# A change to a kernel

A Trainium2 kernel in raw Bass. Each change is traced through the code before it is run; then its result is given, and at the end why.

## The inputs

From the reference program:

~~~python
kernel_name = 'mk_sandwich_d1_jaxref_r8_7ae69b'
~~~

The reference program's inputs, by name, type and shape:

~~~text
L0_attn_x: float32 [2, 2048, 128]
L0_attn_qkv_w: float32 [128, 384]
L0_attn_qkv_b: float32 [384]
L0_attn_rq_w: float32 [128, 32]
L0_attn_rq_b: float32 [32]
L0_attn_rkv_w: float32 [128, 64]
L0_attn_rkv_b: float32 [64]
L0_attn_rout_w: float32 [32, 128]
L0_attn_rout_b: float32 [128]
L0_attn_out_w: float32 [128, 128]
L0_attn_out_b: float32 [128]
L0_attn_gl_w: float32 [8, 1]
L0_attn_gr_w: float32 [8, 1]
L0_ffn_W_router: float32 [128, 4]
L0_ffn_W1: float32 [4, 128, 512]
L0_ffn_b1: float32 [4, 512]
L0_ffn_Wo: float32 [512, 128]
L0_ffn_bo: float32 [128]
L0_ffn_ln_gamma: float32 [128]
L0_ffn_ln_beta: float32 [128]
~~~

## The kernel

This version passes the check below. Parts that the changes do not touch are left out, as marked.

~~~python
from contextlib import ExitStack
import concourse.bass as bass
from concourse import mybir
F32 = mybir.dt.float32
BF16 = mybir.dt.bfloat16
F32R = mybir.dt.float32r
ACT = mybir.ActivationFunctionType
ALU = mybir.AluOpType
AX = mybir.AxisListType
P = 128
B, S, D = 2, 2048, 128
T = B * S
NB = T // P
BB = S // P
H, HD = 16, 8
LH, LHD, LD = 4, 8, 32
NLAT = 64
LCH = S // NLAT
PC = P // LCH
E, I = 4, 512
IT = I // P
CH = 512
NCH = T // CH
CT = CH // P
RING = 8
OCT = NB // RING
LATW = PC * (RING - 1) + NLAT
SLOTS = H // 2
HALF_ROWS = P // 2
LC = 2
STORES = 16 * 3
LOADS = 13
RUNS = ((0, 3), (3, 2), (5, 1))
MROW = 6 * HD
KALL = MROW + 2
NEG = -float(2 ** 100)
SCALE = HD ** -0.5
HZ = HD + 1
# ... lines 39 to 45 stand in the diff
class Step:
    def __init__(self, i, k, period, count):
        self.i, self.k, self.period, self.count = i, k, period, count
    def __add__(self, d):
        return Step(self.i, self.k + d, self.period, self.count)
    def __sub__(self, d):
        return self + (-d)
    def mod(self, m):
        return self.k % m
    def times(self, a, b=0):
        if isinstance(self.i, int):
            return a * (self.period * self.i + self.k) + b
        return self.i * (a * self.period) + (a * self.k + b)
    def over(self, m, a=1, b=0):
        whole = a * (self.k // m) + b
        return whole if isinstance(self.i, int) else self.i * (a * self.period // m) + whole
    @property
    def live(self):
        return not isinstance(self.i, int) or 0 <= self.period * self.i + self.k < self.count
LAG = 5
class Signal:
    def __init__(self, sem, owner, per=1):
        self.sem, self.owner, self.per, self.credit = sem, owner, per, LAG * per
    def after(self, step, k=None):
        k = self.per if k is None else k
        if isinstance(step.i, int) and step.times(1) >= step.count:
            step, k = Step(0, step.count - 1, step.period, step.count), self.per
        value = step.times(self.per, k + self.credit)
        return max(value, 0) if isinstance(value, int) else value
def stand(eng, passed):
    eng.sem_inc(passed, 1)
def keep_warm(nc, bank, filler, count):
    for _ in range(count):
        nc.tensor.matmul(bank, filler[:, 0:P], filler[:], start=True, stop=True)
def open_signals(eng, name, signals):
    for sig in signals:
        if sig.owner == name:
            eng.sem_inc(sig.sem, sig.credit)
class Held:
    def __init__(self, sb, sb_attend):
        self.of_ffn(sb)
        self.of_attend(sb_attend)
    def of_attend(self, sb):
        self.wout = sb("wout", [D, D])
        self.bout = sb("bout", [P, D])
        self.minus1 = sb("minus1", [P, H])
        self.brout = sb("brout", [P, H, HZ])
        self.maskq = sb("maskq", [P, 2, 2 * P])
        self.maskk_f = sb("maskk_f", [P, 2 * P])
        self.maskk = sb("maskk", [P, 2, P], BF16)
        self.valid = sb("valid", [P, 2, OCT])
        early = sb("early", [P, 8 * CH])
        self.split = early[:, 0:6 * CH].bitcast(BF16).rearrange("p (u s a t) -> p u s a t", u=2, s=2, a=3)
        self.rqs = early[0:LD, 6 * CH:8 * CH].rearrange("p (u t) -> p u t", u=2)
        self.w1 = early[:, 0:E * I].rearrange("p (e i) -> p e i", e=E)
        self.sel_f = early[0:3 * E, E * I:E * I + E * P].rearrange("p (e q) -> p e q", e=E)
        self.b1f = early[0:3 * E, E * I + E * P:E * I + E * P + I]
        self.qst = sb("qst", [P, SLOTS, RING * P], BF16)
        self.kst = sb("kst", [P, SLOTS, RING * P], BF16)
        self.vst = sb("vst", [P, NB, H, VW])
        self.rqT = sb("rqT", [P, BB * P])
    def of_ffn(self, sb):
        self.wr = sb("wr", [D, E])
        self.w1hi = sb("w1hi", [D, E, I], F32R)
        self.w1lo = sb("w1lo", [D, E, I], F32R)
        self.wo = sb("wo", [P, IT, D])
        self.b1rest = sb("b1rest", [3 * E, I])
        self.b1rest2 = sb("b1rest2", [3 * E, I])
# ... lines 114 to 122 left out
class InputNorm:
    def __init__(self, nc, sb, sem, X, eps_col, mhalf):
        self.nc, self.X, self.eps_col, self.mhalf = nc, X, eps_col, mhalf
# ... lines 126 to 142 left out
    def deviations(self, pool, n):
        u = n.mod(2)
        pool.wait_ge(self.s_st.sem, self.s_st.after(n))
        self.nc.gpsimd.tensor_tensor(self.ve[:], self.mv[:, u, :, 1], self.eps_col[:], ALU.add)\
            .then_inc(self.s_rs.sem, 1)
        pool.wait_ge(self.s_rs.sem, self.s_rs.after(n, 1))
        self.nc.gpsimd.tensor_tensor(self.rstd[:, u], self.ve[:], self.mhalf[:], ALU.pow).then_inc(self.s_rs.sem, 1)
    def apply(self, dve, n):
        u = n.mod(2)
        dve.wait_ge(self.s_rs.sem, self.s_rs.after(n))
        for t in range(CT):
            last = self.nc.vector.tensor_scalar(self.xf[:, u, t], self.X[:, n.times(CT, t), :],
                                                self.mv[:, u, t, 0:1], self.rstd[:, u, t:t + 1],
                                                ALU.subtract, ALU.mult)
# ... lines 157 to 175 left out
def sandwich(nc, x, qkv_w, qkv_b, rq_w, rq_b, rkv_w, rkv_b, rout_w, rout_b, out_w, out_b, gl_w, gr_w,
             W_router, W1, b1, Wo, bo, ln_gamma, ln_beta,
             c_ident, c_maskq, c_maskk, c_valid, c_heads, c_latrow, c_latcol, c_inpool, c_sel, c_third, c_prio, out):
    with ExitStack() as ctx:
# ... lines 180 to 188 left out
        eps_col = sb("eps_col", [P, CT])
        eps12_col = sb("eps12_col", [P, CT])
        mhalf = sb("mhalf", [P, CT])
# ... lines 192 to 196 left out
        norm = InputNorm(nc, sb, lambda name: ctx.enter_context(nc.semaphore(name)), X, eps_col, mhalf)
# ... lines 198 to 200 left out
        held = Held(sb, lambda name, shape, dt=F32: until_attend.enter_context(nc.sbuf_tensor(name, shape, dt)))
# ... lines 202 to 209 left out
        for_attend += [(held.wout[32 * g:32 * g + 32], by_group[g]) for g in range(4)]
# ... lines 211 to 217 left out
        project(nc, x_dram, qkv_w, qkv_b, rq_w, rq_b, rkv_w, rkv_b, rout_w, rout_b, gl_w, gr_w, c_ident, c_inpool, c_heads, for_attend, held,
                ident, identb, filler, eps_col, eps12_col, mhalf, X, lat_k, lat_v, scratch, s_load, s_out)
        attend(nc, held, for_ffn, norm, ident, identb, filler, eps_col, mhalf, X, lat_k, lat_v, scratch, s_load, s_out)
        until_attend.close()
        ffn(nc, held, norm, ident, filler, eps_col, eps12_col, mhalf, X, out_dram)
def bcast_rows(ap):
    return ap.partition_broadcast(P)
def project(nc, x_dram, qkv_w, qkv_b, rq_w, rq_b, rkv_w, rkv_b, rout_w, rout_b, gl_w, gr_w, c_ident, c_inpool, c_heads, for_attend, held,
            ident, identb, filler, eps_col, eps12_col, mhalf, X, lat_k, lat_v, scratch, s_load, s_out):
    with ExitStack() as ctx:
# ... lines 228 to 366 left out
        def _(dve):
            open_signals(dve, "dve", signals)
            nc.vector.memset(filler[:], 1.0).then_inc(s_filler, 1)
            nc.vector.memset(eps_col[:], EPS).then_inc(s_consts, 1)
            nc.vector.memset(eps12_col[:], LN_EPS).then_inc(s_consts, 1)
            nc.vector.memset(mhalf[:], -0.5).then_inc(s_consts, 1)
# ... lines 373 to 387 left out
            def norm(c):
# ... lines 389 to 391 left out
                for t in range(CT):
                    last = nc.vector.tensor_scalar(xn[:, u, t, :], X[:, c.times(CT, t), :], mv[:, u, t, 0:1],
                                                   rstd[:, u, t:t + 1], ALU.subtract, ALU.mult)
                last.then_inc(s_xn.sem, 1)
            def evacuate(c):
                u = c.mod(2)
                for side, (bias, bank, ready) in enumerate(((bq, psQ, s_q), (bk, psK, s_k))):
                    dve.wait_ge(s_hi.sem, s_hi.after(c, side + 1))
                    dve.wait_ge(s_lo.sem, s_lo.after(c - 2, side + 1))
                    nc.vector.scalar_tensor_tensor(out=resid[:, u, side], in0=bank[:], scalar=bias[:, 0:1],
                                                   in1=split[:, u, side, 2 * side], op0=ALU.add,
                                                   op1=ALU.subtract).then_inc(s_res.sem, 1)
                dve.wait_ge(s_v.sem, s_v.after(c))
                nc.vector.tensor_tensor(
                    held.vst[:, c.times(CT):c.times(CT, CT), :, 0:HD], psV[:].rearrange("p (t h e) -> p t h e", t=CT, h=H),
                    bv[:].rearrange("p (h e) -> p h e", h=H).unsqueeze(1).broadcast_to([P, CT, H, HD]),
                    ALU.add).then_inc(s_vt.sem, 1)
                nc.vector.tensor_tensor(
                    held.vst[:, c.times(CT):c.times(CT, CT), :, HD], psW[:, 0:CT * H].rearrange("p (t h) -> p t h", t=CT),
                    bvg[:].unsqueeze(1).broadcast_to([P, CT, H]), ALU.add).then_inc(s_vt.sem, 1)
            def per_gate(tile, side):
                return glr[0:tile.shape[0], side].unsqueeze(1).broadcast_to([tile.shape[0], H, HD])
            def gate_of_values():
                dve.wait_ge(s_w, all_weights)
                for k, tile in enumerate((wqkv[:, 2 * D:3 * D], bv[:])):
                    nc.vector.tensor_tensor(by_gl[:, k], tile.rearrange("p (h e) -> p h e", h=H), per_gate(tile, 0),
                                            ALU.mult).then_inc(s_gl, 1)
                nc.vector.tensor_scalar(nbrq[:], brq[:], -SCALE, None, ALU.mult).then_inc(s_gl, 1)
                dve.wait_ge(s_gl, 2)
                for k, out in enumerate((wvg, bvg)):
                    nc.vector.tensor_reduce(out[:], by_gl[:, k], AX.X, ALU.add).then_inc(s_gl, 1)
                dve.wait_ge(s_gl, 5)
            def gate_of_remote():
                dve.wait_ge(s_later, 16 * len(later))
                for k, (tile, out) in enumerate(((wrout, routz), (brout_row, held.brout))):
                    rows = tile[:].rearrange("p (h e) -> p h e", h=H)
                    nc.vector.tensor_copy(out[:, :, 0:HD], rows)
                    nc.vector.scalar_tensor_tensor(out=by_gr[0:tile.shape[0], k], in0=rows, scalar=-1.0,
                                                   in1=per_gate(tile, 1), op0=ALU.mult, op1=ALU.mult).then_inc(s_gr, 1)
                dve.wait_ge(s_gr, 2)
                for k, out in enumerate((routz, held.brout)):
                    nc.vector.tensor_reduce(out[:, :, HD], by_gr[0:out.shape[0], k], AX.X, ALU.add).then_inc(s_gr, 1)
# ... lines 434 to 447 left out
            nc.vector.tensor_scalar(pooled[:], psL[:, 2 * P:2 * P + B * NLAT], 1.0 / LCH, None, ALU.mult).then_inc(s_latc, 1)
            dve.wait_ge(s_later, 16 * len(later))
            dve.wait_ge(s_lat, 2)
            nc.vector.tensor_scalar(rkT[:], psL[0:LD, 0:B * NLAT], brk[:, 0:1], None,
                                    ALU.add).then_inc(s_latc, 1)
            nc.vector.tensor_scalar(rvT[:], psL[0:LD, P:P + B * NLAT], brv[:, 0:1], None,
                                    ALU.add).then_inc(s_latc, 1)
# ... lines 455 to 458 left out
            for b in range(B):
                nc.vector.tensor_tensor(rv_half[:, b], per_head(rvT, b)[:, :, 0:HALF_LAT], rows[:, :, 0:HALF_LAT],
                                        ALU.mult)
                nc.vector.tensor_tensor(rv_bd[:, b], per_head(rvT, b), rows, ALU.mult).then_inc(s_latc, 1)
            for b in range(B):
                nc.vector.tensor_tensor(lat_k[0:LD, b].rearrange("r (h l) -> r h l", h=LH),
                                        per_head(rkT, b), rows, ALU.mult).then_inc(s_latc, 1)
# ... lines 466 to 469 left out
        def _(pool):
# ... lines 471 to 474 left out
            def deviations(c):
# ... lines 476 to 478 left out
                nc.gpsimd.tensor_tensor(var_eps[:, u], mv[:, u, :, 1], eps_col[:], ALU.add).then_inc(s_rstd.sem, 1)
                pool.wait_ge(s_rstd.sem, s_rstd.after(c, 1))
                nc.gpsimd.tensor_tensor(rstd[:, u], var_eps[:, u], mhalf[:], ALU.pow).then_inc(s_rstd.sem, 1)
# ... lines 482 to 494 left out
        def _(act):
# ... lines 496 to 499 left out
            nc.scalar.activation(warm[:], eps_col[:], ACT.Copy)
# ... lines 501 to 606 left out
def attend(nc, held, for_ffn, norm, ident, identb, filler, eps_col, mhalf, X, lat_k, lat_v, scratch, s_load, s_out):
    with ExitStack() as ctx:
# ... lines 609 to 618 left out
        wout, bout, brout, minus1 = held.wout, held.bout, held.brout, held.minus1
# ... lines 620 to 630 left out
        both = sb("both", [P, 4, 2, H, HZ])
# ... lines 632 to 643 left out
        mixedT = sb("mixedT", [P, P])
        y = sb("y", [P, 2, D])
        ystats = sb("ystats", [P, 6])
        ymv = sb("ymv", [P, 2, 2])
        yve = sb("yve", [P, 1])
        yrstd = sb("yrstd", [P, 1])
        ybias = sb("ybias", [P, 1])
# ... lines 651 to 656 left out
        psC = ps("psC", [P, 512])
        psRem = psC[:, 0:H * HZ]
# ... lines 659 to 676 left out
        s_sel = signal("s_sel", "pool", len(SELECTED))
# ... lines 678 to 681 left out
        s_local = signal("s_local", "dve")
# ... lines 683 to 696 left out
        s_mixTc = signal("s_mixTc", "act")
        s_proj = signal("s_proj", "pe")
        s_y = signal("s_y", "dve")
        s_ystats = signal("s_ystats", "dve", 2)
        s_yrstd = signal("s_yrstd", "pool", 3)
        s_yn = signal("s_yn", "act")
# ... lines 703 to 749 left out
        def _(pe):
# ... lines 751 to 759 left out
                    last = nc.tensor.matmul(bank[:, a], q, kst[rows, slot, ring(n - 1, 2)], start=True, stop=True)
                else:
                    nc.tensor.matmul(bank[:, a, 0:P], q, kst[rows, slot, ring(n - 1)], start=True, stop=True)
                    last = nc.tensor.matmul(bank[:, a, P:2 * P], q, kst[rows, slot, ring(n)], start=True, stop=True)
                if a == 1:
                    last.then_inc(s_S.sem, 1)
            def beside(bank, x, columns):
                rows = slice(x * HALF_ROWS, (x + 1) * HALF_ROWS)
                nc.tensor.matmul(bank[:, 0:columns], filler[rows, 0:P], filler[rows, 0:columns], start=True, stop=True)
            def sides_of(n):
                return (0, 1) if n.mod(BB) else (1,)
            def masked(n, g):
                return n.mod(BB) == 0 or g not in SELECTED
            def mask_t(n, g):
                sides = sides_of(n)
                pe.wait_ge(s_exp.sem, s_exp.after(n, g + 1 - 2))
                nc.tensor.matmul(psST[g % 2][:].rearrange("p a (s q) -> p a s q", s=2)[:, :, sides[0]:2], identb[:],
                                 maskk[:, sides[0]:2].unsqueeze(1).broadcast_to([P, 2, len(sides), P]),
                                 start=True, stop=False)
            def score_t(n, g, a):
                if a == 0 and not masked(n, g):
                    pe.wait_ge(s_exp.sem, s_exp.after(n, g + 1 - 2))
                unit = g ^ 1
                bank, slot = psST[g % 2], unit // 2 * 2 + a
                rows = slice(unit % 2 * HALF_ROWS, unit % 2 * HALF_ROWS + KALL)
                for side in sides_of(n):
                    last = nc.tensor.matmul(bank[:, a, side * P:(side + 1) * P],
                                            kst[rows, slot, ring(n - 1 + side)], qst[rows, slot, ring(n)],
                                            start=not masked(n, g),
                                            stop=(not masked(n, g) or (a == 1 and side == 1)))
                if a == 1:
                    last.then_inc(s_ST.sem, 1)
            def values(n, G):
                pe.wait_ge(s_exp.sem, s_exp.after(n, 2 * G + 2))
                cleared = [k + 1 for k, unit in enumerate(SELECTED) if unit // 2 == G]
                if cleared:
                    pe.wait_ge(s_sel.sem, s_sel.after(n, cleared[-1]))
                if G == 0:
                    pe.wait_ge(s_pvs.sem, s_pvs.after(n - 1))
                    if n.k == 0:
                        pe.wait_ge(s_consts, 1)
                sides = sides_of(n)
                for side in sides:
                    for t in range(4):
                        unit, a = 2 * G + t // 2, t % 2
                        last = nc.tensor.matmul(
                            psPV[32 * t:32 * t + VW, G * P:(G + 1) * P],
                            vst[:, n.k - 1 + side, SLOTS * (t // 2) + 2 * G + a, :],
                            probs[:, unit, (2 * a + side) * P:(2 * a + side + 1) * P],
                            start=(side == sides[0]), stop=(side == 1), skip_group_check=True)
                last.then_inc(s_pv.sem, 1)
            def emit(s):
                for g in range(UN):
                    if s.live and masked(s, g):
                        mask_t(s, g)
                    if (s + 2).live and g == 0 and (s + 2).mod(LC) == 0:
                        n = s + 2
                        pe.wait_ge(s_load[n.mod(RING) // LC], n.over(RING, 16 * LOADS, 16 * LOADS))
                    if s.live and g == 0:
                        pe.wait_ge(s_mrow[s.mod(2)], s.over(2, 2 * 16, 2 * 16))
                    if s.live and not (s + 2).live and g == 0:
                        pe.wait_ge(s_max.sem, s_max.after(step(0, NB - 1)))
                    for a in range(2):
                        if (s + 2).live:
                            score(s + 2, g, a)
                            if not s.live:
                                beside((psA, psC)[(g + 1) % 2], (g + 1) % 2, 2 * P)
                        if s.live:
# ... lines 828 to 833 stand in the diff
                        pe.wait_ge(s_mixTc.sem, s_mixTc.after(n - 2))
                        for f in range(lat_of(n) // HALF_LAT):
                            last = nc.tensor.transpose(psLP[:, f * P:(f + 1) * P],
                                                       lprob[:, f * P:(f + 1) * P], ident[:])
                        last.then_inc(s_lpT.sem, 1)
                    if g == 1 and (s - 1).live:
                        values(s - 1, 3)
                    if g == 2 and (s - 1).live:
                        n = s - 1
                        pe.wait_ge(s_lpTc.sem, s_lpTc.after(n))
                        pe.wait_ge(s_y.sem, s_y.after(n - 2))
                        parts = (0, 1) if lat_of(n) == NLAT else (2,)
                        for f, part in enumerate(parts):
                            last = nc.tensor.matmul(psRem, lprobT[:, f, :], lat_v[:, n.k // BB, part, :],
                                                    start=(f == 0), stop=(part == parts[-1]))
                        last.then_inc(s_rem.sem, 1)
                    if g == 2 and s.live:
                        pe.wait_ge(s_lexp.sem, s_lexp.after(s - 1))
                        stand(pe, s_pass_pe)
                        nc.tensor.matmul(psA[:, 0:LH * lat_of(s)], rqT[:, s.mod(BB) * P:(s.mod(BB) + 1) * P],
                                         lat_k[:, s.k // BB].rearrange("r (h l) -> r h l", h=LH)[:, :, 0:lat_of(s)],
                                         start=True, stop=True).then_inc(s_lsc.sem, 1)
                    if g == 3 and (s + 1).live:
                        n = s + 1
                        pe.wait_ge(s_neg.sem, s_neg.after(n))
                        pe.wait_ge(s_lpTc.sem, s_lpTc.after(s - 1))
                        nc.tensor.transpose(psM, mparts[:, n.mod(2)].rearrange("p x a h -> p (x a h)"),
                                            identb[:]).then_inc(s_mT.sem, 1)
                    if g == 3 and s.live:
                        values(s, 0)
                    if g == 4 and (s - 2).live:
                        n = s - 2
                        if not (s - 1).live:
                            keep_warm(nc, last_bank, filler, 15)
                        pe.wait_ge(s_mix.sem, s_mix.after(n))
                        if (s + 1).live:
                            pe.wait_ge(s_mTc.sem, s_mTc.after(s + 1))
                        nc.tensor.transpose(psMix, mixed[:], ident[:]).then_inc(s_mixT.sem, 1)
                    if g == 4 and (s - 1).live:
                        n = s - 1
                        pe.wait_ge(s_pvs.sem, s_pvs.after(n))
                        pe.wait_ge(s_remote.sem, s_remote.after(n))
                        for G in range(4):
                            last = nc.tensor.transpose(psC[:, G * P:(G + 1) * P],
                                                       pvs[:, n.mod(2), G * P:(G + 1) * P], ident[:])
# ... lines 879 to 890 stand in the diff
            keep_warm(nc, last_bank, filler, 11)
        @block.vector
        def _(dve):
            open_signals(dve, "dve", signals + norm.signals)
            def maximum(n, g, a):
                mask = maskq[:, 0 if n.mod(BB) else 1]
                if a == 0:
                    dve.wait_ge(s_S.sem, s_S.after(n, g + 1))
                    if g == 0:
                        dve.wait_ge(s_neg.sem, s_neg.after(n - 2))
                    stand(dve, s_pass_dve)
                h = 2 * g + a
                taken = nc.vector.tensor_tensor_reduce(added[:, 2 * (g % 2) + a], psS[g % 2][:, a], mask, 1.0, NEG * 4,
                                                       ALU.add, ALU.max, rowmax[:, n.mod(2), h:h + 1])
                if a == 1:
                    taken.then_inc(s_max.sem, 1)
            def prepare(k):
                b1f, b1hi, b1mid, b1rest, b1rest2 = held.b1f, held.b1hi, held.b1mid, held.b1rest, held.b1rest2
                if k == 0:
                    dve.wait_ge(s_ffn, 16 * len(for_ffn))
                    done = nc.vector.tensor_copy(b1hi[:], b1f[:])
                elif k < 9:
                    dve.wait_ge(s_b1, k)
                if k == 1:
                    done = nc.vector.tensor_tensor(b1rest[:], b1f[:], b1hi[:], ALU.subtract)
                elif k == 2:
                    done = nc.vector.tensor_copy(b1mid[:], b1rest[:])
                elif k == 3:
                    done = nc.vector.tensor_tensor(b1rest2[:], b1rest[:], b1mid[:], ALU.subtract)
                elif k == 4:
                    done = nc.vector.tensor_scalar(b1f[:], b1hi[:], held.third[:, 0:1], None, ALU.mult)
                elif k == 5:
                    done = nc.vector.tensor_scalar(b1rest[:], b1mid[:], held.third[:, 1:2], None, ALU.mult)
                elif k == 6:
                    done = nc.vector.tensor_scalar(b1hi[:], b1rest2[:], held.third[:, 2:3], None, ALU.mult)
                elif k == 7:
                    done = nc.vector.tensor_tensor(b1mid[:], b1rest[:], b1hi[:], ALU.add)
                elif k == 8:
                    done = nc.vector.tensor_tensor(held.b1p[:], b1f[:], b1mid[:], ALU.add)
                elif 9 <= k < 9 + E:
                    e = k - 9
                    dve.wait_ge(s_w1hi, e + 1)
                    done = nc.vector.tensor_tensor(held.w1lo[:, e], held.w1[:, e], held.w1hi[:, e].bitcast(F32),
                                                   ALU.subtract)
                if k < 9 + E:
                    done.then_inc(s_b1, 1)
            def emit(s):
                for g, a in ((g, a) for g in range(UN) for a in range(2)):
                    if (s + 2).live:
                        maximum(s + 2, g, a)
                    if (s.k, g, a) == (-1, UN - 1, 1):
                        nc.vector.memset(psPV[:], 0.0).then_inc(s_consts, 1)
                    if a == 0 and isinstance(s.i, int) and PREPARE <= s.k < PREPARE + 2:
                        prepare(UN * (s.k - PREPARE) + g)
                    if (g, a) == (1, 0) and isinstance(s.i, int) and s.k > NB:
                        norm.apply(dve, chunk(s.k - NB - 1))
# ... lines 947 to 953 stand in the diff
                        nc.vector.bn_aggr(ymv[:, n.mod(2)], ystats[:]).then_inc(s_ystats.sem, 1)
                    if (g, a) == (0, 0) and (s - 2).live:
                        n = s - 2
                        dve.wait_ge(s_ez.sem, s_ez.after(n))
                        nc.vector.tensor_scalar(ez1[:], ez[:], 1.0, None, ALU.add).then_inc(s_gate.sem, 1)
                    if (g, a) == (0, 1) and (s - 2).live:
                        n = s - 2
                        dve.wait_ge(s_gate.sem, s_gate.after(n, 1))
                        nc.vector.reciprocal(gate[:, n.mod(2)], ez1[:]).then_inc(s_gate.sem, 1)
                    if (g, a) == (3, 0) and (s - 1).live:
                        n = s - 1
                        dve.wait_ge(s_rem.sem, s_rem.after(n))
                        dve.wait_ge(s_mix.sem, s_mix.after(n - 4))
                        halves = "p (x g e) -> p g x e"
                        nc.vector.tensor_tensor(both[:, n.mod(4), 1].rearrange("p (g x a) e -> p g x (a e)", x=2, g=4),
                                                psRem.rearrange(halves, x=2, g=4),
                                                brout[:].rearrange("p h e -> p (h e)").rearrange(halves, x=2, g=4),
                                                ALU.add).then_inc(s_remote.sem, 1)
                    if (g, a) == (3, 1) and s.live:
                        dve.wait_ge(s_lsc.sem, s_lsc.after(s))
                        nc.vector.tensor_reduce(lmin[:, s.mod(2)], per_lat(psA, s), AX.X, ALU.min)\
                          .then_inc(s_lmin.sem, 1)
                    heads = psC[:].rearrange("p (h e) -> p h e", h=H)
                    if (g, a) == (4, 1) and (s - 1).live:
                        n = s - 1
                        dve.wait_ge(s_pvT.sem, s_pvT.after(n))
                        sums = heads[:, :, HZ:VW]
                        if n.mod(RING) == 0:
                            nc.vector.tensor_scalar(den[:].unsqueeze(2), sums, 1e-30, None, ALU.max)\
                              .then_inc(s_first, 1)
                            dve.wait_ge(s_first, n.over(RING, 2, 1))
                            nc.vector.reciprocal(den[:], den[:]).then_inc(s_first, 1)
                            dve.wait_ge(s_first, n.over(RING, 2, 2))
                            nc.vector.tensor_scalar(rden[:], den[:], valid[:, 0, bass.ds(n.over(RING), 1)],
                                                    None, ALU.mult).then_inc(s_den.sem, 1)
                        else:
                            nc.vector.reciprocal(rden[:].unsqueeze(2), sums).then_inc(s_den.sem, 1)
                    if (g, a) == (5, 0) and (s - 1).live:
                        n = s - 1
                        dve.wait_ge(s_den.sem, s_den.after(n))
                        nc.vector.tensor_tensor(both[:, n.mod(4), 0], heads[:, :, 0:HZ],
                                                rden[:].unsqueeze(2).broadcast_to([P, H, HZ]),
                                                ALU.mult).then_inc(s_local.sem, 1)
                    if (g, a) == (6, 0) and s.live:
                        dve.wait_ge(s_lexp.sem, s_lexp.after(s))
                        dve.wait_ge(s_lprob.sem, s_lprob.after(s - 1))
                        nc.vector.reciprocal(lrs[:], lsum[:]).then_inc(s_lrs.sem, 1)
                        if s.mod(RING) == 0:
# ... lines 1002 to 1014 stand in the diff
        @block.gpsimd
        def _(pool):
            open_signals(pool, "pool", signals + norm.signals)
            def select(n, g):
                if n.mod(BB) == 0:
                    pool.sem_inc(s_sel.sem, 1)
                    return
                pool.wait_ge(s_exp.sem, s_exp.after(n, g + 1))
                stand(pool, s_pass_pool)
                before, own = (probs[:, g ^ 1].rearrange("p (a side q) -> p a side q", a=2, side=2)[:, :, side]
                               for side in range(2))
                nc.gpsimd.affine_select(out=before, in_=before, compare_op=ALU.is_gt, fill=0.0, base=0,
                                        pattern=[[0, 2], [1 - P, P]], channel_multiplier=P)
                nc.gpsimd.affine_select(out=own, in_=own, compare_op=ALU.is_gt, fill=0.0, base=0,
                                        pattern=[[0, 2], [1, P]], channel_multiplier=-1).then_inc(s_sel.sem, 1)
            def emit(s):
                if (s + 1).live:
                    n = s + 1
                    u = n.mod(2)
                    pool.wait_ge(s_max.sem, s_max.after(n))
                    pool.wait_ge(s_mT.sem, s_mT.after(n - 2))
                    by_half = lambda t: t.rearrange("p (g x a) -> p x g a", x=2, a=2)
                    part = lambda k: mparts[:, u, :, k].rearrange("p x (g a) -> p x g a", a=2)
                    nc.gpsimd.tensor_tensor(part(0), by_half(rowmax[:, u]), by_half(minus1[:]), ALU.mult)\
                      .then_inc(s_neg.sem, 1)
                    pool.wait_ge(s_neg.sem, s_neg.after(n, 1))
                    nc.gpsimd.tensor_tensor(by_half(mrest[:]), by_half(rowmax[:, u]), part(0), ALU.add)\
                      .then_inc(s_neg.sem, 1)
                    pool.wait_ge(s_neg.sem, s_neg.after(n, 2))
                    nc.gpsimd.tensor_tensor(part(1), by_half(mrest[:]), by_half(minus1[:]), ALU.mult)\
# ... lines 1045 to 1061 stand in the diff
                    n = s - 2
                    u = n.mod(2)
                    rem = both[:, n.mod(4), 1, :, 0:HD]
                    pool.wait_ge(s_gate.sem, s_gate.after(n))
                    pool.wait_ge(s_diff.sem, s_diff.after(n))
                    nc.gpsimd.tensor_tensor(gdiff[:].rearrange("p (h e) -> p h e", h=H), diff[:, u, :, 0:HD],
                                            gate[:, u].unsqueeze(2).broadcast_to([P, H, HD]),
                                            ALU.mult).then_inc(s_mix.sem, 1)
                    pool.wait_ge(s_mix.sem, s_mix.after(n, 1))
                    pool.wait_ge(s_mixT.sem, s_mixT.after(n - 1))
                    nc.gpsimd.tensor_tensor(mixed[:].rearrange("p (h e) -> p h e", h=H),
                                            gdiff[:].rearrange("p (h e) -> p h e", h=H), rem,
# ... lines 1074 to 1079 stand in the diff
                    n = s - 1
                    pool.wait_ge(s_local.sem, s_local.after(n))
                    pool.wait_ge(s_remote.sem, s_remote.after(n))
                    pool.wait_ge(s_ez.sem, s_ez.after(n - 2))
                    nc.gpsimd.tensor_tensor(diff[:, n.mod(2)], both[:, n.mod(4), 0], both[:, n.mod(4), 1],
                                            ALU.subtract).then_inc(s_diff.sem, 1)
                if s.live:
                    pool.wait_ge(s_lrs.sem, s_lrs.after(s))
                    if s.mod(RING) == 0:
                        pool.wait_ge(s_lval, s.over(RING, 1, 1))
                    pool.wait_ge(s_lpT.sem, s_lpT.after(s - 1))
                    nc.gpsimd.tensor_tensor(per_lat(lprob, s), per_lat(lexp, s),
                                            lrs[:].unsqueeze(2).broadcast_to([P, LH, lat_of(s)]),
                                            ALU.mult).then_inc(s_lprob.sem, 1)
                    select(s, SELECTED[4])
                if (s - 3).live:
                    n = s - 3
                    pool.wait_ge(s_yn.sem, s_yn.after(n))
                    nc.gpsimd.tensor_tensor(X[:, n.times(1), :], X[:, n.times(1), :], yn[:],
                                            ALU.add).then_inc(s_x1.sem, 1)
            schedule(pool, emit)
        @block.scalar
        def _(act):
            open_signals(act, "act", signals)
            def emit(s):
                for g in range(UN):
                    if s.live:
                        act.wait_ge(s_ST.sem, s_ST.after(s, g + 1))
                        act.wait_ge(s_pv.sem, s_pv.after(s - 1, g // 2 + 1))
                        if s.mod(BB):
                            nc.scalar.activation(probs[:, g ^ 1], psST[g % 2][:].rearrange("p a c -> p (a c)"), ACT.Exp,
                                                 scale=SCALE).then_inc(s_exp.sem, 1)
                        else:
                            nc.scalar.activation(probs[:, g ^ 1].rearrange("p (a c) -> p a c", a=2)[:, :, P:2 * P],
                                                 psST[g % 2][:, :, P:2 * P], ACT.Exp,
                                                 scale=SCALE).then_inc(s_exp.sem, 1)
                    if g == 0 and (s - 1).live:
                        n = s - 1
                        act.wait_ge(s_lpT.sem, s_lpT.after(n))
                        act.wait_ge(s_rem.sem, s_rem.after(n - 1))
                        width = LH * lat_of(n)
                        nc.scalar.activation(lprobT[:].rearrange("p f q -> p (f q)")[:, 0:width], psLP[:, 0:width],
                                             ACT.Copy).then_inc(s_lpTc.sem, 1)
                    if g == 3 and (s + 1).live:
                        n = s + 1
                        act.wait_ge(s_mT.sem, s_mT.after(n))
                        nc.scalar.activation(mT[:, n.mod(2), :], psM, ACT.Copy).then_inc(s_mTc.sem, 1)
                    if g == 2 and (s - 1).live:
                        n = s - 1
                        act.wait_ge(s_pv.sem, s_pv.after(n))
                        act.wait_ge(s_pvT.sem, s_pvT.after(n - 2))
                        nc.scalar.activation(pvs[:, n.mod(2)], psPV[:], ACT.Copy).then_inc(s_pvs.sem, 1)
                    if g == 4 and (s - 2).live:
                        n = s - 2
                        act.wait_ge(s_mixT.sem, s_mixT.after(n))
                        act.wait_ge(s_proj.sem, s_proj.after(n - 1))
                        nc.scalar.activation(mixedT[:], psMix, ACT.Copy).then_inc(s_mixTc.sem, 1)
                    if g == 3 and isinstance(s.i, int) and 0 <= s.k - W1_FROM < E:
                        if s.k == W1_FROM:
                            act.wait_ge(s_ffn, 16 * len(for_ffn))
                            nc.scalar.activation(held.sel[:], held.sel_f[:], ACT.Copy)
                        e = s.k - W1_FROM
                        nc.scalar.activation(held.w1hi[:, e], held.w1[:, e], ACT.Copy).then_inc(s_w1hi, 1)
                    if g in (4, 5) and s.live:
                        if g == 4:
                            act.wait_ge(s_lmin.sem, s_lmin.after(s))
                            act.wait_ge(s_lprob.sem, s_lprob.after(s - 1))
                        for h in range(2 * (g - 4), 2 * (g - 4) + 2):
# ... lines 1148 to 1155 left out
                    if g == 6 and (s - 3).live:
                        n = s - 3
                        act.wait_ge(s_yrstd.sem, s_yrstd.after(n))
                        act.wait_ge(s_x1.sem, s_x1.after(n - 1))
                        nc.scalar.activation(yn[:], y[:, n.mod(2)], ACT.Identity, bias=ybias[:, 0:1],
                                             scale=yrstd[:, 0:1]).then_inc(s_yn.sem, 1)
            schedule(act, emit)
def ffn(nc, held, norm, ident, filler, eps_col, eps12_col, mhalf, X, out_dram):
    with ExitStack() as ctx:
# ... lines 1165 to 1225 left out
        s_y = signal("s_fy", "dve")
# ... lines 1227 to 1260 left out
        def _(pe):
# ... lines 1262 to 1280 left out
            def emit(c):
# ... lines 1282 to 1303 left out
                if (c - 1).live:
                    m = c - 1
                    pe.wait_ge(s_gelu.sem, s_gelu.after(m))
                    pe.wait_ge(s_y.sem, s_y.after(m - 1))
# ... lines 1308 to 1348 left out
        def _(dve):
# ... lines 1350 to 1357 left out
            def finish(n):
                u = n.mod(2)
                if not last_chunk(n):
                    dve.wait_ge(s_rs3.sem, s_rs3.after(n))
                    for t in range(CT):
                        last = nc.vector.tensor_scalar(y5[:, t], y4[:, u, t], mv3[:, u, t, 0:1],
                                                       rstd3[:, u, t:t + 1], ALU.subtract, ALU.mult)
# ... lines 1365 to 1367 left out
                    nc.vector.tensor_tensor(res[:, u], y5[:], X[:, bass.ds(n.times(CT), CT), :], ALU.add)\
# ... lines 1369 to 1377 left out
                for t in range(CT):
                    last = nc.vector.scalar_tensor_tensor(out=res[:, u, t], in0=y5[:, t],
                                                          scalar=rstd3[:, u, t:t + 1],
                                                          in1=X[:, n.times(CT, t), :], op0=ALU.mult, op1=ALU.add)
                last.then_inc(s_res.sem, 1)
            def emit(c):
                if (c + 2).live and c.live:
                    norm.statistics(dve, c + 2)
                if (c + 1).live:
# ... lines 1387 to 1395 left out
                    nc.vector.tensor_tensor(rank[:], iseq[:], prio[:].unsqueeze(1).broadcast_to([P, CT, E]),
                                            ALU.mult).then_inc(s_oh.sem, 1)
# ... lines 1398 to 1421 left out
                if (c - 1).live:
# ... lines 1423 to 1425 left out
                    nc.vector.tensor_tensor(y1[:], psY[:].rearrange("p (t d) -> p t d", t=CT), XF[:, n.mod(2)],
                                            ALU.add).then_inc(s_y.sem, 1)
                    dve.wait_ge(s_y.sem, s_y.after(n))
# ... lines 1429 to 1431 left out
                if (c + 1).live:
# ... lines 1433 to 1435 left out
                    for e in range(E):
# ... lines 1437 to 1439 left out
                        nc.vector.tensor_tensor(xehi[:, u, e], psE[e % 2][:], xfThi[:, u].bitcast(F32), ALU.mult)
                        nc.vector.tensor_tensor(xelo[:, u, e], psE[e % 2][:], xfTlo[:, u].bitcast(F32), ALU.mult)\
                          .then_inc(s_xe.sem, 1)
                if (c - 1).live and not last_chunk(c - 1):
# ... lines 1444 to 1446 left out
                    for t in range(CT):
                        last = nc.vector.tensor_scalar(y2[:, t], y1[:, t], mv2[:, n.mod(2), t, 0:1],
                                                       rstd2[:, n.mod(2), t:t + 1], ALU.subtract, ALU.mult)
                    last.then_inc(s_y2.sem, 1)
                if last_chunk(c - 1):
# ... lines 1452 to 1455 left out
                    for t in range(CT):
                        last = nc.vector.scalar_tensor_tensor(out=y2[:, t], in0=y1[:, t], scalar=mv2[:, u, t, 0:1],
                                                              in1=gamma[:], op0=ALU.subtract, op1=ALU.mult)
# ... lines 1459 to 1461 left out
                    for t in range(CT):
                        last = nc.vector.scalar_tensor_tensor(out=y4[:, u, t], in0=y2[:, t],
                                                              scalar=rstd2[:, u, t:t + 1], in1=beta[:],
                                                              op0=ALU.mult, op1=ALU.add)
# ... lines 1466 to 1468 left out
        def _(pool):
            open_signals(pool, "pool", signals)
            def deviations(sig, n, which, mv, eps, rstd):
                u = n.mod(2)
                nc.gpsimd.tensor_tensor(ve[:, which], mv[:, u, :, 1], eps[:], ALU.add).then_inc(sig.sem, 1)
                pool.wait_ge(sig.sem, sig.after(n, 1))
                nc.gpsimd.tensor_tensor(rstd[:, u], ve[:, which], mhalf[:], ALU.pow).then_inc(sig.sem, 1)
            def emit(c):
                if (c + 2).live and c.live:
                    norm.deviations(pool, c + 2)
                if (c + 1).live:
# ... lines 1480 to 1482 left out
                    pool.wait_ge(s_y.sem, s_y.after(n - 2))
                    nc.gpsimd.tensor_tensor(XF[:, u], xf[:, u], bob[:].unsqueeze(1).broadcast_to([P, CT, D]),
                                            ALU.add).then_inc(s_XF.sem, 1)
                if (c - 2).live:
                    n = c - 2
                    pool.wait_ge(s_st3.sem, s_st3.after(n))
                    deviations(s_rs3, n, 1, mv3, eps_col, rstd3)
# ... lines 1490 to 1493 left out
                if (c - 1).live and not last_chunk(c - 1):
                    n = c - 1
                    pool.wait_ge(s_y2.sem, s_y2.after(n))
                    nc.gpsimd.tensor_tensor(y3[:], y2[:], gamma[:].unsqueeze(1).broadcast_to([P, CT, D]),
                                            ALU.mult).then_inc(s_aff.sem, 1)
                    pool.wait_ge(s_aff.sem, s_aff.after(n, 1))
                    pool.wait_ge(s_res.sem, s_res.after(n - 2, 1))
                    nc.gpsimd.tensor_tensor(y4[:, n.mod(2)], y3[:], beta[:].unsqueeze(1).broadcast_to([P, CT, D]),
                                            ALU.add).then_inc(s_aff.sem, 1)
# ... lines 1503 to 1537 left out
    before = np.where((j >= i) & ~((i == 0) & (j == 0)), 0.0, NEG)
# ... lines 1539 to 1583 left out
~~~

## The check

Each version is built for the chip and then run in the instruction-level simulator with its race detector on. The run must end, and the outputs must be finite and agree with the reference within bounds. A version can fail by a data race, a semaphore race, a deadlock, NaN or inf, wrong values, a read of memory that it has not written, or a refusal by the build. The simulator fills memory that was never written with NaN and refuses most reads of bytes that still belong to an earlier tile.

## Change 1, to the kernel above

~~~diff
--- before.py
+++ after.py
@@ -39,7 +39,7 @@
 VW = HZ + 1
 HALF_LAT = NLAT // 2
 UN = H // 2
-SELECTED = (0, 2, 3, 4, 6)
+SELECTED = (0, 2, 4, 6, 7)
 PAIR_OF_ONES = 1.0 + 2.0 ** -9 - 2.0 ** -16
 EPS = 1e-5
 LN_EPS = 1e-12
@@ -828,6 +828,12 @@
                             if not (s + 2).live:
                                 beside(psS[g % 2][:].rearrange("p a k -> p (a k)"), g % 2, 2 * P)
                             score_t(s, g, a)
+                    if g == 0 and (s - 3).live:
+                        n = s - 3
+                        pe.wait_ge(s_mixTc.sem, s_mixTc.after(n))
+                        pe.wait_ge(s_local.sem, s_local.after(n + 1))
+                        nc.tensor.matmul(psC[:, 0:D], mixedT[:], wout[:], start=True,
+                                         stop=True).then_inc(s_proj.sem, 1)
                     if g == 0 and (s - 1).live:
                         n = s - 1
                         pe.wait_ge(s_lprob.sem, s_lprob.after(n))
@@ -879,12 +885,6 @@
                         last.then_inc(s_pvT.sem, 1)
                     if g == 5 and s.live:
                         values(s, 1)
-                    if g == 6 and (s - 2).live:
-                        n = s - 2
-                        pe.wait_ge(s_mixTc.sem, s_mixTc.after(n))
-                        pe.wait_ge(s_local.sem, s_local.after(n + 1))
-                        nc.tensor.matmul(psC[:, 0:D], mixedT[:], wout[:], start=True,
-                                         stop=True).then_inc(s_proj.sem, 1)
                     if g == 7 and s.live:
                         values(s, 2)
             schedule(pe, emit)
@@ -947,7 +947,7 @@
                     if (g, a) == (1, 0) and isinstance(s.i, int) and NB <= s.k < NB + 2:
                         dve.wait_ge(s_x1.sem, s_x1.after(step(0, CT * (s.k - NB + 1) - 1)))
                         norm.statistics(dve, chunk(s.k - NB))
-                    if (g, a) == (0, 0) and (s - 3).live:
+                    if (g, a) == (2, 0) and (s - 3).live:
                         n = s - 3
                         dve.wait_ge(s_ystats.sem, s_ystats.after(n, 1))
                         stand(dve, s_pass_dve)
@@ -1002,13 +1002,13 @@
                             dve.wait_ge(s_lrs.sem, s_lrs.after(s))
                             nc.vector.tensor_scalar(lrs[:], lrs[:], valid[:, 1, bass.ds(s.over(RING), 1)],
                                                     None, ALU.mult).then_inc(s_lval, 1)
-                    if (g, a) == (7, 0) and (s - 2).live:
-                        n = s - 2
+                    if (g, a) == (1, 0) and (s - 3).live:
+                        n = s - 3
                         dve.wait_ge(s_proj.sem, s_proj.after(n))
                         dve.wait_ge(s_yn.sem, s_yn.after(n - 2))
                         nc.vector.tensor_tensor(y[:, n.mod(2)], psC[:, 0:D], bout[:], ALU.add).then_inc(s_y.sem, 1)
-                    if (g, a) == (7, 1) and (s - 2).live:
-                        n = s - 2
+                    if (g, a) == (1, 1) and (s - 3).live:
+                        n = s - 3
                         dve.wait_ge(s_y.sem, s_y.after(n))
                         nc.vector.bn_stats(ystats[:], y[:, n.mod(2)]).then_inc(s_ystats.sem, 1)
             schedule(dve, emit)
@@ -1045,17 +1045,6 @@
                       .then_inc(s_neg.sem, 1)
                 if isinstance(s.i, int) and s.k > NB:
                     norm.deviations(pool, chunk(s.k - NB - 1))
-                if (s - 3).live:
-                    n = s - 3
-                    pool.wait_ge(s_ystats.sem, s_ystats.after(n))
-                    pool.wait_ge(s_yn.sem, s_yn.after(n - 1))
-                    nc.gpsimd.tensor_tensor(yve[:], ymv[:, n.mod(2), 1:2], eps_col[:, 0:1],
-                                            ALU.add).then_inc(s_yrstd.sem, 1)
-                    pool.wait_ge(s_yrstd.sem, s_yrstd.after(n, 1))
-                    nc.gpsimd.tensor_tensor(yrstd[:], yve[:], mhalf[:, 0:1], ALU.pow).then_inc(s_yrstd.sem, 1)
-                    pool.wait_ge(s_yrstd.sem, s_yrstd.after(n, 2))
-                    nc.gpsimd.tensor_scalar(ybias[:], ymv[:, n.mod(2), 0:1], yrstd[:, 0:1], -1.0, ALU.mult,
-                                            ALU.mult).then_inc(s_yrstd.sem, 1)
                 if s.live:
                     select(s, SELECTED[0])
                 if (s - 2).live:
@@ -1074,6 +1063,18 @@
                                             ALU.add).then_inc(s_mix.sem, 1)
                 if s.live:
                     select(s, SELECTED[1])
+                if (s - 3).live:
+                    n = s - 3
+                    pool.wait_ge(s_ystats.sem, s_ystats.after(n))
+                    pool.wait_ge(s_yn.sem, s_yn.after(n - 1))
+                    nc.gpsimd.tensor_tensor(yve[:], ymv[:, n.mod(2), 1:2], eps_col[:, 0:1],
+                                            ALU.add).then_inc(s_yrstd.sem, 1)
+                    pool.wait_ge(s_yrstd.sem, s_yrstd.after(n, 1))
+                    nc.gpsimd.tensor_tensor(yrstd[:], yve[:], mhalf[:, 0:1], ALU.pow).then_inc(s_yrstd.sem, 1)
+                    pool.wait_ge(s_yrstd.sem, s_yrstd.after(n, 2))
+                    nc.gpsimd.tensor_scalar(ybias[:], ymv[:, n.mod(2), 0:1], yrstd[:, 0:1], -1.0, ALU.mult,
+                                            ALU.mult).then_inc(s_yrstd.sem, 1)
+                if s.live:
                     select(s, SELECTED[2])
                     select(s, SELECTED[3])
                 if (s - 1).live:
~~~

### Trace

1. Hunks in order.
 - `SELECTED` becomes (0,2,4,6,7). It touches `masked`, `mask_t`, `score_t`, `values`, `select`, `probs`, `psST` and the count of `s_sel`.
 - PE: the projection into `psC[:, 0:D]` moves from g=6 for s-2 to g=0 for s-3. It touches `s_mixTc`, `s_local`, `s_proj`, `mixedT`.
 - DVE: `bn_aggr` moves from (0,0) to (2,0), still for s-3. The `y` add and `bn_stats` move from (7,0),(7,1) for s-2 to (1,0),(1,1) for s-3.
 - Pool: the `yve`/`yrstd`/`ybias` block moves from before `select(s, SELECTED[0])` to between selections 1 and 2. A fresh `if s.live:` guards selections 2 and 3.

2. `SELECTED` length is still 5, so `s_sel` has `per` 5, and each step still calls `select` five times. In `values`, `cleared[-1]` by `unit // 2 == G`: G=0 gives 1, G=1 gives 2 (unit 2), G=2 gives 3 (unit 4), G=3 gives 5 (units 6 and 7 at k=3,4). Pool issues them in that order, each `select` incrementing on its second `affine_select`. Is the first `affine_select` finished by then? The two touch different columns of the same 128 partitions. Each core does its own share of the first before the second, and the increment joins all cores, so the count covers both.

3. Does `select(n, 7)` clear the right tile? It edits `probs[:, g ^ 1]` = `probs[:, 6]` after `s_exp.after(n, 8)`, and ACT writes `probs[:, g ^ 1]` at g=7 with that eighth increment. `values(n, 3)` reads units 6 and 7 and waits for all eight exps and `s_sel` 5. Rewriting at step n+1, g=6 waits `s_pv.after(s - 1, 4)`, after those reads. The tile is safe.

4. Masking on PE. For n.mod(BB) nonzero, g=1,3,5 now take `mask_t` with `start=True`, and `score_t` adds with `start=False`. g=7 now has `start=not masked` true and waits `s_exp.after(n, 6)` at a=0 itself; `psST[1]` was last read by exp 6. For g=3, `mask_t` waits exp 2, the last reader of `psST[1]`. Each unit is masked exactly once: added by matmul, or zeroed by `affine_select`. n.mod(BB)==0 stays all masked, with `select` only incrementing. The values therefore keep their meaning.

5. `psC` ownership, middle step s=10. PE: g=0 proj(7) after `s_mixTc(7)` and `s_local(8)`; g=2 rem(9) after `s_y(7)` (n-2 with n=9); g=4 pvT(9) after `s_remote(9)`; step 11 g=0 proj(8) after `s_local(9)`. DVE reads: `y(7)` at (1,0) after `s_proj(7)`, remote(9) at (3,0) after `s_rem(9)`, sums and local(9) at (4,1),(5,0) after `s_pvT(9)`. The `local` increment comes after the sums read on the same queue, through `s_den`. Every change of owner in the bank has a wait. `beside` on `psC` runs only while `not s.live` and (s+2) is live, that is s=-2,-1; the first proj is at s=3.

6. `mixedT`, one buffer. ACT at step 10, g=4 writes mixedT(8) after `s_proj.after(n - 1)` = proj(7), issued at g=0 of the same step. PE between them needs nothing from that write: the lpT transpose at g=0 waits `s_mixTc.after(n - 2)` = 7, written by ACT at step 9. Neither a race nor a circle appears.

7. `y`, `ystats`, `ymv`. y(7) writes slot 1 after `s_yn(5)`. bn_stats(7) at (1,1) waits `s_y(7)`, and bn_aggr(7) at (2,0) waits `s_ystats.after(n, 1)`; the loop reaches (2,0) after (1,1), although the aggr text stands higher. Is `ystats` overwritten too early? bn_aggr(6) ran at step 9 (2,0), and Pool waited its `s_ystats(6)`, then ACT's yn(6). The direct order for bn_stats(7) is its wait for `s_y(7)`, whose increment comes after bn_aggr(6) on DVE. `ymv` slot 1: bn_aggr(7) follows y(7), which waited yn(5), which waited all three increments of `s_yrstd(5)`. This holds.

8. Pool's moved block. `yve`, `yrstd`, `ybias` are rewritten after `s_yn.after(n - 1)`, the last reader of `yrstd` and `ybias`, which itself waited for `s_yrstd`. It waits for `s_ystats(s-3)` from DVE (2,0). DVE up to there needs S units 0 to 2 of s+2, proj(s-3), ez(s-2) and neg(s). neg(s) and the matching selections come from Pool step s-1. PE through g=2 needs lprob(s-1), sel(s-1,5) and y(s-3). None needs Pool's later part of step s. ACT's yn(s-3) at g=6 needs the block; Pool before it needs only exp(s,1) and exp(s,3), from g=0 and g=2.

9. The later selections. Selection 3 now waits exp(s,7), ACT g=6, and sits before diff(s-1) and lprob(s). Could ACT need either before finishing exp(s,7)? At g=4 it waits `s_lprob.after(s - 1)`, the earlier step. PE's values(s,2) at g=7 needs only sel 3 (exp 5). DVE (6,0) waits lprob(s-1). Selection 4 waits exp(s,8); ACT g=7 needs ST(s,8) and pv(s-1,4), from PE g=7 and g=1. ACT g=6 runs exp first, then yn(s-3), already served by step 8. The one consumer not seen is `ez`, which needs diff; its activation lies in omitted lines 1148 to 1155. Were it to stand at g=5 and wait diff(s-1), a circle would form; at g=6 after the exp, or at g=7, none does. The printed lines do not decide its g.

10. What else wanted the old places? DVE (0,0) of ez(s-2) needs the previous step's ez, and that needs diff(s-2) from Pool step s-1, ahead of selection 4 there. Pool's mix(s-2) waits gate and diff, then mixT(n-1), all available. diff(s-1) waits `s_local(s-1)`, DVE (5,0), which depends on PE g=4 only; PE g=4 needs mix(s-2), issued on Pool before selection 1. No circle comes through here.

11. Ends. s=3 is the first trip: proj(0), y(0), aggr(0), Pool(0), yn(0) all in step 3. Last: n=31 needs s=34. Pool's x1 and ACT's yn already use s-3, and all engines use `schedule`, whose body is unseen. At s=33 PE's g=4 `keep_warm` on `last_bank` runs after proj(30) at g=0; the bank's identity is left out. x1(31) and norm statistics wait on named tokens, so the later y does not unorder them. Operands keep their engines: the PSUM readers remain DVE and ACT.

12. Weighing. No printed line gives a race, a wrong count or a bad operand. The riskiest new access is proj(s-3) writing `psC` at g=0, closed by `s_local.after(n + 1)` before it and `s_y.after(n - 2)` after it. The residual risk is a deadlock if the unseen `ez` activation comes before exp 7 on ACT. The forecast is a pass.

Verdict before the run: it passes the check (chance of passing: 80 in 100).

### Result

The version failed with a data race.

~~~text
PsumBankConflict: PSUM bank conflict (core 0): PE WRITE(psC) and the earlier DVE READ(psC) both use PSUM bank 7, partitions 0-31, and nothing orders them: the earlier instruction is DVE instruction #1544 and engine PE is only synchronized with DVE instructions through #1531.
Prior Instruction I-7585 : DVE TensorTensor wait:S[s_yn]>=34 out=[dt.float32@y_set:[[256, 128], [1, 128]]] in=[dt.float32@psC_set:[[512, 128], [1, 128]], dt.float32@bout_set:[[128, 128], [1, 128]]] op=AluOpType.add  update:S[s_y]++1
Current Instruction I-5672 :  PE Matmult wait:S[s_local]>=37 out=[dt.float32@psC_set:[[512, 128], [1, 128]]] in=[dt.float32@wout_set:[[128, 128], [1, 128]], dt.float32@mixedT_set:[[128, 128], [1, 128]]] start_tensor_calc=True stop_tensor_calc=True tile_size=(128, 128) tile_position=(0, 0)  update:S[s_proj]++1
~~~

## Trying a fix

The message sets a PE projection into `psC` (bank 7) against an earlier DVE `y` add. The add's `s_yn` wait of 34 is 28+1+5, so it is y(30). The projection's 37 is 31+1+5; proj(30) precedes y(30), so this is proj(31), whose `s_local.after(n + 1)` is clamped to token 31. In the middle, the remote matmul's `s_y.after(n - 2)` separates y from the next projection; at s=33 no token 32 exists, so it is absent. Formerly y(30) preceded gate(31) on DVE, and gate(31) reached PE through mix(31) and `s_mixTc`. The new `(g, a) == (1, 0)` placement puts y(30) after gate(31) at (0, 1). The projection must itself wait for the previous y; waiting there covers every step.

~~~diff
--- before.py
+++ after.py
@@ -833,4 +833,5 @@
                         pe.wait_ge(s_mixTc.sem, s_mixTc.after(n))
                         pe.wait_ge(s_local.sem, s_local.after(n + 1))
+                        pe.wait_ge(s_y.sem, s_y.after(n - 1))
                         nc.tensor.matmul(psC[:, 0:D], mixedT[:], wout[:], start=True,
                                          stop=True).then_inc(s_proj.sem, 1)
~~~

proj(31) now waits for `s_y` 36, which y(30) supplies at s=33, (1, 0). For proj(0) the value is 5, covered by the opening credit. The next increment, y(n), waits for proj(n), so it follows the new wait and cannot race with it. No circle forms, because y(n-1) belongs to the preceding step. The moved order may still hide a second fault in left-out lines, but the message already lies near the end of the block, so a pass is likely. Chance of passing: 88 in 100.

The patched version passed the check.

The pass confirms that proj(31) needed an order behind y(30) and that no second fault hid behind it in this check; the patched version was not run on a chip. The patch cures the fault. On middle trips the remote matmul already waited for that y, so only the last trip gains order. The moved stages and the new `SELECTED` stay, though no run tested any hunk alone.

## Why change 1 failed

The deciding rule is in the Trainium skill's PSUM page: a TensorE write and a VectorE read of one bank and quadrant must be ordered, whichever bytes they touch. Before the change two paths ordered them: the DVE queue up to gate(31), and Pool's wait for `s_ystats` of 30 ahead of mix(31).

On a chip an overlap raises an error and the reader mostly gets wrong data; the code allows that overlap, which was not run on a chip.

The trace in hindsight. Step 5 failed. It concluded "Every change of owner in the bank has a wait" from the middle trip s=10, where proj(8) waits for local(9), behind `y(7)`. The last trip was not traced for this pair.

Step 11 reached "n=31 needs s=34" but did not evaluate `s_local.after(n + 1)` there; its "the later y does not unorder them" speaks of x1(31) and the norm statistics, not of `psC`. Step 12 then named the same wait as the closing line; its other line, `s_y.after(n - 2)`, belongs to rem, whose last trip is n=31 and reaches only `y(29)`. Its "No printed line gives a race" was therefore false.

Step 8 looked at Pool's moved block for buffer reuse and for circles, not for the order that its `s_ystats` wait had given to mix(31). The circle through `ez` raised in step 9 is absent: the patched version keeps that order of Pool work and ends its run.

Two smaller slips did not decide the result. Step 3 puts the rewrite of `probs[:, 6]` at g=6, but `probs[:, g ^ 1]` makes it g=7; the `s_pv` wait has the same value there. Step 10 says that DVE (5,0) depends on PE g=4 only, but while s+2 is live `maximum` at (5,0) waits for the sixth unit of `s_S`, which comes from PE g=5; no circle follows from it.

To carry over. When a pipelined stage is moved by a step, recompute its waits for the last trip, where a wait on step n+1 clamps to the last real step, and check that this wait or another still puts the stage behind every PSUM access that must come before it.
